# A change to a kernel

A Trainium2 kernel in raw Bass. Each change is traced through the code before it is run; then its result is given, and at the end why.

## The inputs

From the reference program:

~~~python
kernel_name = 'mk_decoder_preln_d2_seqx_r4_5f9f77'
~~~

The reference program's inputs, by name, type and shape:

~~~text
x: float32 [8, 112, 512]
ctx_2048: float32 [8, 375, 512]
mask_BxS2_ik0: int32 [8, 375]
mask_BxS2_bk0: bool [8, 375]
L0_attn_wq: float32 [512, 512]
L0_attn_bq: float32 [512]
L0_attn_wk: float32 [512, 512]
L0_attn_bk: float32 [512]
L0_attn_wv: float32 [512, 512]
L0_attn_bv: float32 [512]
L0_attn_wo: float32 [512, 512]
L0_attn_bo: float32 [512]
L0_xattn_Wq: float32 [512, 512]
L0_xattn_bq: float32 [512]
L0_xattn_Wk: float32 [512, 512]
L0_xattn_bk: float32 [512]
L0_xattn_Wv: float32 [512, 512]
L0_xattn_bv: float32 [512]
L0_xattn_Wo: float32 [512, 512]
L0_xattn_bo: float32 [512]
L0_xattn_ln_gamma: float32 [512]
L0_xattn_ln_beta: float32 [512]
L0_xattn_residual_scale: float32 []
L0_ffn_ln1_w: float32 [512]
L0_ffn_ln2_w: float32 [512]
L0_ffn_Wq: float32 [512, 4096]
L0_ffn_Wk: float32 [512, 512]
L0_ffn_Wv: float32 [512, 512]
L0_ffn_Wo: float32 [4096, 512]
L0_ffn_Wr: float32 [512, 32]
L0_ffn_expert_bias: float32 [32]
L0_ffn_Wg: float32 [32, 512, 256]
L0_ffn_Wu: float32 [32, 512, 256]
L0_ffn_Wd: float32 [32, 256, 512]
L0_ffn_Wsg: float32 [512, 256]
L0_ffn_Wsu: float32 [512, 256]
L0_ffn_Wsd: float32 [256, 512]
L1_attn_Wq: float32 [512, 512]
L1_attn_Wk: float32 [512, 512]
L1_attn_Wv: float32 [512, 512]
L1_attn_Wo: float32 [512, 512]
L1_attn_learnable_bias: float32 [32, 256]
L1_attn_softmax_offset: float32 [32]
L1_xattn_norm_w: float32 [512]
L1_xattn_wq: float32 [512, 512]
L1_xattn_wk: float32 [512, 512]
L1_xattn_wv: float32 [512, 512]
L1_xattn_wo: float32 [512, 512]
L1_xattn_wg: float32 [512, 512]
L1_ffn_w_gate: float32 [2048, 512]
L1_ffn_w_up: float32 [2048, 512]
L1_ffn_w_down: float32 [512, 2048]
~~~

## The kernel

This version passes the check below. Parts that the changes do not touch are left out, as marked.

~~~python
from collections import namedtuple
from contextlib import ExitStack, contextmanager
import numpy as np
import concourse.bass as bass
from concourse import mybir
F32 = mybir.dt.float32
F32R = mybir.dt.float32r
BF16 = mybir.dt.bfloat16
I32 = mybir.dt.int32
U8 = mybir.dt.uint8
ALU = mybir.AluOpType
ACT = mybir.ActivationFunctionType
AX_X = mybir.AxisListType.X
P = 128
B, S, D = 8, 112, 512
KC = D // P
T = B * S
NH = 2
HB = B // NH
HT = T // NH
# ... lines 21 to 26 left out
E_MOE, TOPK, EI = 32, 8, 256
NC = EI // P
NP_ = 3
# ... lines 30 to 35 stand in the diff
FFN = 2048
NG = 4
GQ = 8
PW = EW // NP_
CONSTS = {}
_at = 0
for _name, _w in (("ident", P), ("halves", 2), ("causal", S),
                  ("cos16", S), ("sin16", S), ("cos128", S), ("sin128", S), ("power", B)):
    CONSTS[_name] = (_at, _w)
    _at += _w
# ... lines 46 to 52 stand in the diff
ROWS = {}
_at = 0
for _name, _w in (("a_bv", D), ("a_bo", D), ("x_bv", D), ("x_bo", D), ("gamma", D), ("beta", D),
# ... lines 56 to 62 left out
def semaphores(nc, name):
    taken = []
    def sem(n):
        taken.append(nc.alloc_semaphore(f"{name}_{n}"))
        return taken[-1]
    yield sem
    nc.clear_and_free_semaphores(taken)
    nc.all_engine_barrier()
# ... lines 71 to 88 left out
def normalise(nc, g, name, src, kind, eps2=0.0, w=None, keep=None, early=None,
              first=False, ahead=()):
    with ExitStack() as ctx:
        def sb(n, shape):
            return ctx.enter_context(nc.sbuf_tensor(f"{name}_{n}", shape, F32))
        sem = ctx.enter_context(semaphores(nc, name))
# ... lines 95 to 97 left out
        stats = g.stats
# ... lines 99 to 104 left out
        stats_done, aggr_done, var_done, rstd_done, h_done = map(sem, ("stats", "aggr", "var", "rstd", "h"))
# ... lines 106 to 108 left out
        if early:
            early_in, early_hi, early_lo = map(sem, ("early_in", "early_hi", "early_lo"))
        block = ctx.enter_context(nc.Block())
        if early:
            @block.sync
            def _(sp):
                early.load(sp, early_in)
                for dst, src, arrived in ahead:
                    sp.dma_start(dst, src).then_inc(arrived, 16)
# ... lines 118 to 156 left out
        def _(pool):
            if kind != "rms":
                pool.wait_ge(var_done, 1)
                pool.tensor_tensor(rstd[:, :], var[:, :], g.const("power")[0:S, :], ALU.pow).then_inc(rstd_done, 1)
            if kind != "ln":
                pool.wait_ge(ms_done, 1)
                pool.tensor_tensor(rrms[:, :], ms[:, :], g.const("power")[0:S, :], ALU.pow).then_inc(rrms_done, 1)
            if early:
                early.split_low(pool, early_hi, early_lo)
# ... lines 166 to 181 left out
        def _(pe):
            for b in range(B):
                pe.wait_ge(ready, b + 1)
                if b >= 4:
                    pe.wait_ge(lo_done, b - 3)
                for k in range(KC):
                    t = pe.transpose(g.bank[b % 4][:, k * S:(k + 1) * S], y[:, b, k * P:(k + 1) * P],
                                     g.const("ident")[0:S, 0:S])
                t.then_inc(tr_done, 1)
# ... lines 191 to 194 left out
def project(nc, g, name, w_dram, M, out, weights, bias=None, scale=None, rope=None, value=None, also=None,
            early=None, meanwhile=None):
    with ExitStack() as ctx:
        def sb(n, shape, dt=F32):
            return ctx.enter_context(nc.sbuf_tensor(f"{name}_{n}", shape, dt))
        sem = ctx.enter_context(semaphores(nc, name))
# ... lines 201 to 205 left out
        if early:
            early_in, early_hi, early_lo = map(sem, ("early_in", "early_hi", "early_lo"))
# ... lines 208 to 221 left out
        block = ctx.enter_context(nc.Block())
# ... lines 223 to 391 left out
def self_attention(nc, g, name, x, qT, kT, v, heads, scale, bias, wo_dram, tables_dram, wo_bias=None, sink=None, bias_in=None,
                   halves=None):
    SG = heads // 16
# ... lines 395 to 397 left out
    with ExitStack() as ctx:
        def sb(n, shape, dt=F32):
            return ctx.enter_context(nc.sbuf_tensor(f"{name}_{n}", shape, dt))
        sem = ctx.enter_context(semaphores(nc, name))
# ... lines 402 to 420 left out
        block = ctx.enter_context(nc.Block())
# ... lines 422 to 428 left out
        def _(sp):
            sp.dma_start(wo[:, :, :], wo_dram).then_inc(wo_in, 16)
            sp.dma_start(tables[:, :], tables_dram).then_inc(tables_in, 16)
# ... lines 432 to 450 left out
        def _(act):
            def take_q(b):
                if b >= 2:
                    act.wait_ge(s_done, SG * (b - 1))
                for i in range(2):
                    act.activation(q_half[:, b % 2, i], qT[:, :, b * S:(b + 1) * S], ACT.Copy,
                                   scale=halves[:, i:i + 1]).then_inc(q_done, 1)
# ... lines 458 to 605 left out
def cross_attention(nc, g, name, x, qT, ctx_dram, context, w_hi, w_lo, wo_dram, kind, k_bias=None, v_bias=None,
# ... lines 607 to 610 left out
    with ExitStack() as ctx:
        def sb(n, shape, dt=F32):
            return ctx.enter_context(nc.sbuf_tensor(f"{name}_{n}", shape, dt))
        sem = ctx.enter_context(semaphores(nc, name))
# ... lines 615 to 628 left out
            stats = sb("stats", [S, 6])
# ... lines 630 to 641 left out
            one_row = sb("one_row", [P, S], BF16)
# ... lines 643 to 645 left out
        block = ctx.enter_context(nc.Block())
# ... lines 647 to 649 left out
        def _(sp):
            sp.dma_start(wo[:, :, :], wo_dram).then_inc(wo_in, 16)
            for b in range(1, B):
                if b > 1:
                    sp.wait_ge(c_lo_done, b - 1)
                sp.dma_start(c_raw[:, :, :], ctx_dram[b]).then_inc(c_in, 16)
# ... lines 656 to 760 left out
            def rows_of(b):
                dve.wait_ge(y_done, b + 1)
                if clip:
                    dve.scalar_tensor_tensor(y_rows[:, :], ps_y[0:S, :], norm.rs, norm.bo_rs,
                                             ALU.mult, ALU.add).then_inc(rows_done, 1)
                else:
                    dve.tensor_tensor(y_rows[:, :], ps_y[0:S, :], gate[:, b, :], ALU.mult).then_inc(rows_done, 1)
# ... lines 768 to 995 left out
def group_attention(nc, g, name, x2, q, kT, v, weights, wq_dram, wo_dram, rope, causal):
# ... lines 997 to 1001 left out
    scale = float(P) ** -0.5
    with ExitStack() as ctx:
        def sb(n, shape, dt=F32):
            return ctx.enter_context(nc.sbuf_tensor(f"{name}_{n}", shape, dt))
        sem = ctx.enter_context(semaphores(nc, name))
# ... lines 1007 to 1026 left out
        block = ctx.enter_context(nc.Block())
# ... lines 1028 to 1033 left out
        def unit_of(i):
            return i // UG, i // GQ % NH, i % GQ
# ... lines 1036 to 1319 left out
def moe(nc, g, name, x, x2, w, wr_dram, bias, consts_dram, w_dram, rows_dram, sums_dram):
    with ExitStack() as ctx:
        def sb(n, shape, dt=F32):
            return ctx.enter_context(nc.sbuf_tensor(f"{name}_{n}", shape, dt))
        sem = ctx.enter_context(semaphores(nc, name))
        mc = sb("consts", [P, NMCONST])
        y = sb("y", [S, B, D])
# ... lines 1327 to 1333 stand in the diff
        scT = sb("scT", [E_MOE, T])
        score = sb("score", [S, B, E_MOE])
        biased = sb("biased", [S, B, E_MOE])
        largest = sb("largest", [S, B, TOPK])
# ... lines 1338 to 1342 left out
        before = sb("before", [S, S], BF16)
        steps = sb("steps", [E_MOE, 2 * E_MOE], BF16)
        ones = sb("ones16", [S, S], BF16)
        over = sb("over", [E_MOE, T // P])
        nb = sb("nb", [E_MOE, 1])
        nb16 = sb("nb16", [E_MOE, P], BF16)
        first = sb("first", [S, E_MOE])
        key = sb("key", [S, B, E_MOE])
        place = sb("place", [S, B, TOPK])
        blk = sb("blk", [S, B, TOPK])
        row = sb("row", [S, B, TOPK])
# ... lines 1354 to 1360 stand in the diff
        idx = sb("idx", [P, NBC], I32)
        rows = sb("slot_rows", [P, 3, HR])
        zero = rows[:, 2, :]
        bT = sb("bT", [P, 2, KC, P])
        silu = sb("silu", [P, 2, EI])
        prod = sb("prod", [P, 2, EI])
        aT = sb("aT", [P, 2, NC, P])
        yb = sb("yb", [P, 2, D])
        ps_n, ps_r = g.bank[0:4], g.bank[4:6]
        ps_gu, ps_a, ps_d, ps_t = g.bank[0:2], g.bank[2], g.bank[3:5], g.bank[5:7]
        ps_c, ps_l = g.bank[5], g.bank[7]
        ps_pos = ps_c[0:S, 0:B * E_MOE].rearrange("p (b e) -> p b e", b=B)
        ps_cnt = ps_c[0:E_MOE, 256:258]
# ... lines 1374 to 1399 stand in the diff
            sp.dma_start(mc[:, :], consts_dram).then_inc(consts_in, 16)
# ... lines 1401 to 1432 stand in the diff
                                        ).then_inc(rows_in[n % 3], 16)
            def scatter(n):
                pool.wait_ge(yb_done, n + 1)
                if n >= 2:
                    pool.wait_ge(summed[n % 2], 16 * (n // 2))
                pool.indirect_dma_start(sums_dram[n % 2][:, :], bass.IndirectOffsetOnAxis(ap=idx[:, n:n + 1], axis=0),
                                        yb[:, n % 2, :], None, compute_op=ALU.add).then_inc(summed[n % 2], 16)
            pool.memset(zero, 0.0).then_inc(zero_set, 1)
# ... lines 1441 to 1443 left out
            for b in range(B):
                pool.tensor_tensor(x[:, b, :], x[:, b, :], x2[:, b, :], ALU.add).then_inc(x_done, 1)
            pool.wait_ge(idx_done, 2)
# ... lines 1447 to 1471 stand in the diff
                if u >= 2:
                    act.wait_ge(dn_done, u - 1)
                act.activation(aT[:, u % 2, :, 0:S], ps_a[:, u % 2 * EI:(u % 2 + 1) * EI]
                               .rearrange("p (c s) -> p c s", c=NC)[:, :, 0:S], ACT.Copy).then_inc(aT_done, 1)
# ... lines 1476 to 1482 stand in the diff
                act.wait_ge(tr_done, b + 1)
                act.activation(hT[:, :, b * S:(b + 1) * S],
                               ps_n[b % 4][:, 0:KC * S].rearrange("p (k s) -> p k s", k=KC), ACT.Copy).then_inc(hT_done, 1)
            for t in range(NH):
                act.wait_ge(sc_done, t + 1)
                act.activation(scT[:, t * HT:(t + 1) * HT], ps_r[t][0:E_MOE, 0:HT], ACT.Copy).then_inc(scT_done, 1)
# ... lines 1489 to 1525 stand in the diff
                                  ALU.add).then_inc(step, 1)
                dve.wait_ge(step, 1)
                for b in range(B):
                    dve.max(largest[:, b, :], biased[:, b, :]).then_inc(step, 1)
                for b in range(B):
                    dve.wait_ge(step, 2 + b)
                    dve.match_replace(replaced[:, b, :], largest[:, b, :], biased[:, b, :], NEG).then_inc(step, 1)
                dve.wait_ge(step, 1 + 2 * B)
# ... lines 1534 to 1541 left out
                dve.tensor_tensor(score[:, :, :], part[:, :, :], r_total[:, :].unsqueeze(2).broadcast_to([S, B, E_MOE]),
                                  ALU.mult).then_inc(step, 1)
            def count_blocks():
                dve.wait_ge(pos_done, 1)
                dve.tensor_copy(nb[:, :], ps_cnt[:, 0:1]).then_inc(nb_step, 1)
                dve.wait_ge(nb_step, 1)
                dve.tensor_scalar(over[:, :], mconst("blocks")[0:E_MOE], nb[:, 0:1], None, ALU.is_lt).then_inc(nb_step, 1)
                dve.wait_ge(nb_step, 2)
# ... lines 1550 to 1566 stand in the diff
                for b in range(B):
                    dve.max(place[:, b, :], key[:, b, :]).then_inc(key_step, 1)
                dve.wait_ge(key_step, 3 + B)
                dve.tensor_scalar(place[:, :, :], place[:, :, :], 1.0, None, ALU.subtract).then_inc(key_step, 1)
                dve.wait_ge(key_step, 4 + B)
                dve.tensor_scalar(blk[:, :, :], place[:, :, :], 1.0 / P, 0.498, ALU.mult, ALU.subtract).then_inc(key_step, 1)
                dve.wait_ge(key_step, 5 + B)
                dve.tensor_scalar(blk[:, :, :], blk[:, :, :], 12582912.0, 12582912.0, ALU.add, ALU.subtract
                                  ).then_inc(key_step, 1)
# ... lines 1576 to 1582 stand in the diff
                dve.wait_ge(list_done, B)
                dve.tensor_scalar(spare[:, :], ps_l[:, 0:NBC], 0.0, mconst("spare"), ALU.is_equal, ALU.mult
                                  ).then_inc(idx_done, 1)
                dve.wait_ge(idx_done, 1)
                dve.scalar_tensor_tensor(idx[:, :], ps_l[:, 0:NBC], -1.0, spare[:, :], ALU.add, ALU.add
                                         ).then_inc(idx_done, 1)
            for b in range(B):
                dve.bn_aggr(mv[:, b, :], g.stats[:, b, :]).then_inc(aggr_done, 1)
# ... lines 1591 to 1594 left out
            dve.memset(ones[:, :], 1.0).then_inc(c16_done, 1)
            dve.wait_ge(rrms_done, 1)
            for b in range(B):
                dve.scalar_tensor_tensor(y[:, b, :], x2[:, b, :], rrms[:, b:b + 1], w, ALU.mult, ALU.mult
                                         ).then_inc(y_done, 1)
# ... lines 1600 to 1605 stand in the diff
            prod_shared(1)
            add_shared(0)
            places()
# ... lines 1609 to 1635 stand in the diff
                dve.scalar_tensor_tensor(prod[:, u % 2, :], ps_gu[u % 2][:, EI:2 * EI],
# ... lines 1637 to 1648 stand in the diff
                                ).then_inc(aT_done, 1)
            for n in range(NBLK):
                prod_block(n)
# ... lines 1652 to 1669 stand in the diff
                for c in range(NC):
                    t = pe.transpose(ps_a[:, u % 2 * EI + c * P:u % 2 * EI + c * P + m], prod[0:m, u % 2, c * P:(c + 1) * P],
# ... lines 1672 to 1683 stand in the diff
                return o.then_inc(dn_done, 1)
# ... lines 1685 to 1696 stand in the diff
                o.then_inc(list_done, 1)
            for b in range(B):
                pe.wait_ge(y_done, b + 1)
# ... lines 1700 to 1706 left out
            for t in range(NH):
# ... lines 1708 to 1711 left out
                o.then_inc(sc_done, 1)
            for b in range(B):
                if b % HB == 0:
                    pe.wait_ge(scT_done, b // HB + 1)
                t = pe.transpose(g.bank[6][0:S, b * E_MOE:(b + 1) * E_MOE], scT[:, b * S:(b + 1) * S],
                                 g.const("ident")[0:E_MOE, 0:E_MOE])
            t.then_inc(sct_done, 1)
# ... lines 1719 to 1725 stand in the diff
                o = pe.matmul(ps_pos[:, b + 1:B, :], ones[:, :],
                              chosen[:, b, :].unsqueeze(1).broadcast_to([S, B - 1 - b, E_MOE]),
                              start=False, stop=(b == B - 2))
            for b in range(B):
                o = pe.matmul(ps_cnt, chosen[:, b, :], ones[:, 0:2], start=(b == 0), stop=(b == B - 1))
            o.then_inc(pos_done, 1)
            shared_down(0)
# ... lines 1733 to 1761 stand in the diff
                    pe.wait_ge(bT_done, n - 1)
# ... lines 1763 to 1811 stand in the diff
    with ExitStack() as ctx:
        def sb(n, shape, dt=F32):
            return ctx.enter_context(nc.sbuf_tensor(f"{name}_{n}", shape, dt))
        sem = ctx.enter_context(semaphores(nc, name))
        raw, w_hi, w_lo = weights
        silu = sb("silu", [P, NC, HT])
        prod = sb("prod", [P, NC, HT])
# ... lines 1819 to 1821 left out
        ps_g, ps_u, ps_d = g.bank[0:2], g.bank[2:4], g.bank[4:8]
# ... lines 1823 to 1825 left out
        block = ctx.enter_context(nc.Block())
# ... lines 1827 to 1839 left out
        def _(sp):
            def body(e, slot, first, last):
                if not first:
                    sp.wait_ge(lo_done, NP_ * e)
                    sp.dma_start(raw[:, :], w_dram[bass.ds(e, 1)].squeeze(0)).then_inc(raw_in, 16)
                if share is not None:
                    sp.wait_ge(sh_done, U * e + U)
                    sp.dma_start(share[:, slot, :],
                                 shares_dram[bass.ds(e, 1), :].squeeze(0).partition_broadcast(P)).then_inc(share_in[slot], 16)
            each_expert(sp, body)
# ... lines 1850 to 1922 left out
        def _(pe):
            def gate_up(e, slot, n):
# ... lines 1925 to 1933 left out
            def down(e, slot, t):
# ... lines 1935 to 1955 left out
def add_back(nc, g, name, x, acc, out=None):
    with semaphores(nc, name) as sem, nc.Block() as block:
        t_done, x_done, stored = map(sem, ("t", "x", "stored"))
        @block.tensor
        def _(pe):
            for b in range(B):
                if b >= 4:
                    pe.wait_ge(x_done, b - 3)
                for k in range(KC):
                    t = pe.transpose(g.bank[b % 4][0:S, k * P:(k + 1) * P], acc[:, k, b * S:(b + 1) * S], g.const("ident"))
                t.then_inc(t_done, 1)
        @block.vector
        def _(dve):
            for b in range(B):
                dve.wait_ge(t_done, b + 1)
                dve.tensor_tensor(x[:, b, :], g.bank[b % 4][0:S, :], x[:, b, :], ALU.add).then_inc(x_done, 1)
                if out is None:
                    dve.wait_ge(x_done, b + 1)
                    dve.bn_stats(g.stats[:, b, :], x[:, b, :])
        if out is not None:
            @block.sync
            def _(sp):
                for i in range(2):
                    sp.wait_ge(x_done, HB * (i + 1))
                    sp.dma_start(out[HB * i:HB * (i + 1)].rearrange("b s d -> s b d"), x[:, HB * i:HB * (i + 1), :]
                                 ).then_inc(stored, 16)
                sp.wait_ge(stored, 32)
@contextmanager
def transposed(nc, g, name):
    with nc.sbuf_tensor(f"{name}_hT_hi", [P, KC, T], F32R) as hi, nc.sbuf_tensor(f"{name}_hT_lo", [P, KC, T], F32R) as lo:
# ... lines 1986 to 1992 left out
def program(nc, a, out):
    with ExitStack() as ctx:
        def sb(n, shape, dt=F32):
            return ctx.enter_context(nc.sbuf_tensor(n, shape, dt))
        g = Shared()
        g.bank = [ctx.enter_context(nc.psum_tensor(f"bank{i}", [P, 512], F32)) for i in range(8)]
# ... lines 1999 to 2003 left out
        def row(n):
            at, width = ROWS[n]
            return rows0[:, at:at + width] if at < NROW0 else rows[:, at - NROW0:at - NROW0 + width]
        g.row = row
# ... lines 2008 to 2011 left out
        g.ones = sb("ones", [P, 32])
        g.stats = sb("stats", [S, B, 6])
        rs = sb("rs", [P, 1])
        m_rows = nc.dram_tensor("m_rows", (TROWS, HR), F32).ap()
        m_sums = [nc.dram_tensor(f"m_sum{i}", (TROWS, D), F32).ap() for i in range(2)]
        x_in = nc.alloc_semaphore("x_in")
        loaded = nc.alloc_semaphore("loaded")
        ready = nc.alloc_semaphore("ready")
        x_kv_in, x_ctx_in, y_kv_in, y_ctx_in, b_bias_in, y_mask_in = (
            nc.alloc_semaphore(n) for n in ("x_kv_in", "x_ctx_in", "y_kv_in", "y_ctx_in", "b_bias_in", "y_mask_in"))
# ... lines 2022 to 2026 left out
            def _(sp):
                sp.dma_start(x[:, :, :], a["x"].rearrange("b s d -> s b d")).then_inc(x_in, 16)
                sp.dma_start(consts[:, :], a["consts"]).then_inc(x_in, 16)
                sp.wait_ge(x_in, 32)
            @block.scalar
            def _(act):
                act.dma_start(pvec[:, :], a["pvec"]).then_inc(loaded, 16)
                act.dma_start(x_mask[:, :], a["x_mask"]).then_inc(loaded, 16)
                act.dma_start(y_mask[:, :], a["y_mask"]).then_inc(loaded, 16)
                act.wait_ge(x_in, 32)
                act.dma_start(rows0[:, :], a["rows"][0:NROW0].partition_broadcast(P)).then_inc(loaded, 16)
                act.dma_start(rows[:, :], a["rows"][NROW0:NROW].partition_broadcast(P)).then_inc(loaded, 16)
# ... lines 2039 to 2041 left out
                def _(dve):
                    dve.memset(g.ones[:, :], 1.0).then_inc(ready, 1)
                    dve.wait_ge(loaded, 16 * 5)
                    dve.tensor_scalar(x_high[:, :], x_mask[:, :], 0.5, 100.0, ALU.is_gt, ALU.mult).then_inc(ready, 1)
                    dve.tensor_copy(y_valid[:, :], y_mask[:, :]).then_inc(ready, 1)
                    dve.tensor_scalar(rs[:, :], g.row("res_scale"), 0.0, 0.3, ALU.max, ALU.min).then_inc(ready, 1)
                    dve.wait_ge(ready, 4)
                    dve.tensor_scalar(bo_rs[:, :], g.row("x_bo"), rs[:, 0:1], None, ALU.mult).then_inc(ready, 1)
                    dve.tensor_scalar(x_high[:, :], x_high[:, :], 50.0, None, ALU.subtract).then_inc(ready, 1)
# ... lines 2051 to 2053 left out
        def first_pair(w_dram, weights, reuses=False):
# ... lines 2055 to 2058 left out
        def expert_weights(st, name):
            return (st.enter_context(nc.sbuf_tensor(f"{name}_raw", [P, EW], F32)),
                    st.enter_context(nc.sbuf_tensor(f"{name}_w_hi", [P, 2, EW], F32R)),
                    st.enter_context(nc.sbuf_tensor(f"{name}_w_lo", [P, 2, EW], F32R)))
# ... lines 2063 to 2098 left out
        with nc.sbuf_tensor("f_x2", [S, B, D], F32) as x2:
            with ExitStack() as st:
# ... lines 2101 to 2105 left out
                with transposed(nc, g, "f"):
                    normalise(nc, g, "f_norm", x, "ln_rms", eps2=1e-5, w=g.row("ln1_w")[0:S], keep=x2,
                              early=first_pair(a["f_wk"], weights))
                    project(nc, g, "f_k", a["f_wk"], NG, kT, weights, rope=rope, value=(a["f_wv"], v, NG, P, None),
                            early=first_pair(a["f_wq"][0], weights, reuses=True))
                    with nc.sbuf_tensor("f_q", [P, GQ, T], F32) as q:
# ... lines 2112 to 2118 stand in the diff
            v = st.enter_context(nc.sbuf_tensor("b_v", [S, B, 2 * D], F32))
            bias = st.enter_context(nc.sbuf_tensor("b_bias", [S, 32, S], F32))
            with transposed(nc, g, "b"), ExitStack() as w:
                weights = weight_pair(w, "b")
                y_mask_row = w.enter_context(nc.sbuf_tensor("y_mask_row", [P, B * S2], U8))
# ... lines 2124 to 2173 left out
def packed(i):
# ... lines 2175 to 2186 left out
        at = np.arange(P) % half
# ... lines 2188 to 2195 left out
        to = np.arange(P)
# ... lines 2197 to 2202 left out
    def put_m(name, v):
        m[:v.shape[0], MCONSTS[name][0]:MCONSTS[name][0] + v.shape[1]] = v
    at = np.arange(P)
    put_m("count", np.tile(at[None, :], (P, 1)).astype(np.float32))
    put_m("before", (at[:S, None] < at[None, :S]).astype(np.float32))
    put_m("steps", np.concatenate([at[:E_MOE, None] < at[None, :E_MOE], at[:E_MOE, None] <= at[None, :E_MOE]],
                                  axis=1).astype(np.float32))
# ... lines 2210 to 2215 stand in the diff
         "norm_w": "L1_xattn_norm_w", "expert_bias": "L0_ffn_expert_bias", "offset": "L1_attn_softmax_offset",
         "res_scale": "L0_xattn_residual_scale"}
    order = np.arange(32).reshape(2, 2, 4, 2).transpose(0, 2, 1, 3).reshape(-1)
    o["rows"] = np.concatenate([np.reshape(i[r[n]][order] if n == "offset" else i[r[n]], -1) for n in ROWS])
    o["pvec"] = np.concatenate([i[n].reshape(KC, P).T for n in ("L0_attn_bq", "L0_attn_bk", "L0_xattn_bq", "L0_xattn_bk")],
# ... lines 2221 to 2263 left out
~~~

## The check

Each version is built for the chip and then run in the instruction-level simulator with its race detector on. The run must end, and the outputs must be finite and agree with the reference within bounds. A version can fail by a data race, a semaphore race, a deadlock, NaN or inf, wrong values, a read of memory that it has not written, or a refusal by the build. The simulator fills memory that was never written with NaN and refuses most reads of bytes that still belong to an earlier tile.

## Change 1, to the kernel above

~~~diff
--- before.py
+++ after.py
@@ -30,6 +30,7 @@
 NBLK = B * S * TOPK // P + E_MOE - 1
 NBC = NBLK + NBLK % 2
 RING = 4
+FRONT = 5
 TROWS = (T // P + 1) * P
 HR = D + E_MOE
 EW = 2 * KC * EI + NC * D
@@ -46,7 +47,8 @@
 NCONST = _at
 MCONSTS = {}
 _at = 0
-for _name, _w in (("count", P), ("before", S), ("steps", 2 * E_MOE), ("blocks", T // P), ("token", B), ("spare", 1)):
+for _name, _w in (("count", P), ("before", S), ("steps", 2 * E_MOE), ("blocks", T // P), ("token", B), ("spare", 1),
+                  ("id", 2), ("own", E_MOE)):
     MCONSTS[_name] = (_at, _w)
     _at += _w
 NMCONST = _at
@@ -1327,7 +1329,7 @@
         hT = sb("hT", [P, KC, T])
         wr = sb("wr", [P, KC, E_MOE])
         shared = sb("shared", [P, EW])
-        ring = sb("ring", [P, RING * EW])
+        ring = sb("ring", [P, (RING + 1) * EW])
         mv = sb("mv", [S, B, 2])
         ms = sb("ms", [S, B])
         rrms = sb("rrms", [S, B])
@@ -1354,7 +1356,17 @@
         ended = sb("ended", [E_MOE, 1])
         past = sb("past", [E_MOE, NBC], BF16)
         etab = sb("etab", [1, NBC], I32)
+        used = sb("used", [E_MOE, 1])
+        used16 = sb("used16", [E_MOE, 2], BF16)
+        rank = sb("rank", [E_MOE, 1])
+        ranked = sb("ranked", [E_MOE, E_MOE], BF16)
+        id16 = sb("id16", [E_MOE, 2], BF16)
+        ended16 = sb("ended16", [E_MOE, 2], BF16)
+        rtab = sb("rtab", [1, NBC], I32)
+        order = sb("order", [1, E_MOE], I32)
         ends = sb("ends", [1, E_MOE], I32)
+        to_slot = sb("to_slot", [1, E_MOE])
+        slots_at = sb("slots_at", [1, E_MOE], I32)
         one_row = sb("one_row", [S, 4, TOPK, P], F32R)
         one_blk = sb("one_blk", [S, 4, TOPK, NBC], F32R)
         spare = sb("spare", [P, NBC])
@@ -1374,26 +1386,37 @@
         ps_start = ps_c[0:S, 260:260 + 2 * E_MOE]
         ps_end = ps_c[0:E_MOE, 328:330]
         ps_etab = ps_c[0:E_MOE, 332:332 + NBC]
+        ps_rank = ps_c[0:E_MOE, 420:422]
+        ps_rtab = g.bank[6][0:2, 0:NBC]
+        ps_order = g.bank[6][0:2, 96:96 + E_MOE]
+        ps_ends = g.bank[6][0:2, 128:128 + E_MOE]
+        ps_used = g.bank[6][0:2, 160:160 + E_MOE]
         def mconst(n):
             return mc[:, MCONSTS[n][0]:MCONSTS[n][0] + MCONSTS[n][1]]
         (consts_in, wr_in, shared_in, ring_in, rows_set, tail_set, share_set, sums_set) = map(sem, (
             "consts_in", "wr_in", "shared_in", "ring_in", "rows_set", "tail_set", "share_set", "sums_set"))
-        spare_set, x_out = sem("spare_set"), sem("x_out")
+        sum_in = [sem("sum_in0"), sem("sum_in1")]
         rows_in = [sem(f"rows_in{i}") for i in range(3)]
         summed = [sem(f"summed{i}") for i in range(2)]
         (zero_set, c16_done, aggr_done, sq_done, ms_done, rrms_done, y_done, tr_done, hT_done, x_done) = map(sem, (
             "zero", "c16", "aggr", "sq", "ms", "rrms", "y", "tr", "hT", "x"))
-        (sc_done, scT_done, sct_done, sig_done, step, pos_done, nb_step, start_done, key_step, etab_mm, etab_done,
+        (sc_done, scT_done, sct_done, sig_done, step, pos_done, nb_step, start_done, key_step, etab_done,
          or_done, list_done, idx_done) = map(sem, (
-             "sc", "scT", "sct", "sig", "step", "pos", "nb_step", "start", "key_step", "etab_mm", "etab", "or",
+             "sc", "scT", "sct", "sig", "step", "pos", "nb_step", "start", "key_step", "etab", "or",
              "list", "idx"))
         (gu_done, silu_done, prod_done, at_done, aT_done, dn_done, add_done) = map(sem, (
             "gu", "silu", "prod", "at", "aT", "dn", "add"))
         (bt_done, bT_done, yb_done) = map(sem, ("bt", "bT", "yb"))
+        (tab_step, rank_mm, tab_mm, tabs_done, ob_done, row_done, first_sum, total_sum) = map(sem, (
+            "tab_step", "rank_mm", "tab_mm", "tabs", "ob", "row", "first_sum", "total_sum"))
         block = ctx.enter_context(nc.Block())
         STEP_MASK = 2 * B + 2
         STEP_SHARE = 2 * B + 6
-        NU = B + NBLK
+        LAST = (NBLK - 1) % 2
+        def unit_of(b):
+            return b if b < FRONT else NBLK + b
+        def added_by(u):
+            return min(u + 1, FRONT) + max(u - FRONT - NBLK + 1, 0)
         @block.sync
         def _(sp):
             sp.dma_start(wr[:, :, :], wr_dram).then_inc(wr_in, 16)
@@ -1401,32 +1424,39 @@
             sp.dma_start(shared[:, :], w_dram[E_MOE]).then_inc(shared_in, 16)
             sp.wait_ge(zero_set, 1)
             sp.dma_start(rows_dram[T:TROWS, :], zero).then_inc(tail_set, 16)
-            sp.dma_start(sums_dram[0][T:TROWS, :], zero[:, 0:D]).then_inc(spare_set, 16)
-            sp.dma_start(sums_dram[1].rearrange("(a p) d -> p a d", p=P),
-                         zero[:, 0:D].unsqueeze(1).broadcast_to([P, TROWS // P, D])).then_inc(sums_set, 16)
-            for e in range(RING):
-                if e:
-                    sp.wait_ge(ring_in, 16 * e)
-                sp.dma_start(ring[:, e * EW:(e + 1) * EW], w_dram[e]).then_inc(ring_in, 16)
+            for i in range(2):
+                sp.dma_start(sums_dram[i].rearrange("(a p) d -> p a d", p=P),
+                             zero[:, 0:D].unsqueeze(1).broadcast_to([P, TROWS // P, D])).then_inc(sums_set, 16)
             for b in range(B):
                 sp.wait_ge(y_done, b + 1)
                 sp.dma_start(rows_dram[b * S:(b + 1) * S, 0:D], y[:, b, :]).then_inc(rows_set, 16)
             sp.wait_ge(step, STEP_SHARE)
             sp.dma_start(rows_dram[0:T, D:HR].rearrange("(b s) e -> s b e", b=B), score[:, :, :]).then_inc(share_set, 16)
-            for b in range(B):
-                sp.wait_ge(add_done, b + 1)
-                sp.dma_start(sums_dram[0][b * S:(b + 1) * S, :], x[:, b, :]).then_inc(x_out, 16)
-            sp.wait_ge(etab_done, 2)
-            for e in range(RING, E_MOE):
-                last = sp.value_load(ends[0:1, e - RING:e - RING + 1], min_val=0, max_val=NBLK)
-                sp.wait_ge(ring_in, 16 * e)
-                sp.wait_ge(dn_done, last + B)
-                sp.dma_start(ring[:, e % RING * EW:(e % RING + 1) * EW], w_dram[e]).then_inc(ring_in, 16)
+            sp.wait_ge(tabs_done, 4)
+            for r in range(E_MOE):
+                if r >= RING:
+                    last = sp.value_load(ends[0:1, r - RING:r - RING + 1], min_val=0, max_val=NBLK)
+                expert = sp.value_load(order[0:1, r:r + 1], min_val=0, max_val=E_MOE - 1)
+                at = sp.value_load(slots_at[0:1, r:r + 1], min_val=0, max_val=RING * EW)
+                if r:
+                    sp.wait_ge(ring_in, 16 * r)
+                if r >= RING:
+                    sp.wait_ge(dn_done, last + FRONT)
+                sp.dma_start(ring[:, bass.ds(at, EW)], w_dram[bass.ds(expert, 1)].squeeze(0)).then_inc(ring_in, 16)
+            sp.wait_ge(ring_in, 16 * E_MOE)
+            for i, into in ((1 - LAST, y), (LAST, x2)):
+                sp.wait_ge(summed[i], 16 * ((NBLK + 1 - i) // 2))
+                if i == LAST:
+                    sp.wait_ge(x_done, B)
+                for h in range(B // 2):
+                    sp.dma_start(into[:, 2 * h:2 * h + 2, :],
+                                 sums_dram[i][2 * h * S:2 * (h + 1) * S, :].rearrange("(b s) d -> s b d", b=2)
+                                 ).then_inc(sum_in[i], 16)
         @block.gpsimd
         def _(pool):
             def gather(n):
                 if n >= 3:
-                    pool.wait_ge(prod_done, B + n - 2)
+                    pool.wait_ge(prod_done, FRONT + n - 2)
                     pool.wait_ge(bt_done, n - 2)
                 pool.indirect_dma_start(rows[:, n % 3, :], None, rows_dram[:, :],
                                         bass.IndirectOffsetOnAxis(ap=idx[:, n:n + 1], axis=0)
@@ -1447,25 +1477,20 @@
             pool.wait_ge(rows_set, 16 * B)
             pool.wait_ge(tail_set, 16)
             pool.wait_ge(share_set, 16)
-            pool.wait_ge(spare_set, 16)
-            pool.wait_ge(sums_set, 16)
+            pool.wait_ge(sums_set, 32)
             for n in range(3):
                 gather(n)
             for n in range(NBLK):
                 if n + 3 < NBLK:
                     gather(n + 3)
-                if n == 1:
-                    pool.wait_ge(x_out, 16 * B)
                 if n:
                     scatter(n - 1)
             scatter(NBLK - 1)
-            for i in range(2):
-                pool.wait_ge(summed[i], 16 * ((NBLK + 1 - i) // 2))
         @block.scalar
         def _(act):
             def silu_of(u):
                 act.wait_ge(gu_done, u + 1)
-                m = S if u < B else P
+                m = P if FRONT <= u < FRONT + NBLK else S
                 act.activation(silu[0:m, u % 2, :], ps_gu[u % 2][0:m, 0:EI], ACT.Silu).then_inc(silu_done, 1)
             def collect_a(u):
                 act.wait_ge(at_done, u + 1)
@@ -1476,7 +1501,7 @@
             def collect_rows(n):
                 act.wait_ge(bt_done, n + 1)
                 if n >= 2:
-                    act.wait_ge(gu_done, B + n - 1)
+                    act.wait_ge(gu_done, FRONT + n - 1)
                 act.activation(bT[:, n % 2], ps_t[n % 2][:, :].rearrange("p (k s) -> p k s", k=KC),
                                ACT.Copy).then_inc(bT_done, 1)
             for b in range(B):
@@ -1489,37 +1514,53 @@
             act.wait_ge(sct_done, 1)
             act.activation(score[:, :, :], g.bank[6][0:S, 0:B * E_MOE].rearrange("p (b e) -> p b e", b=B),
                            ACT.Sigmoid).then_inc(sig_done, 1)
+            def weigh_blocks(b):
+                act.wait_ge(ob_done, b + 1)
+                act.activation(one_blk[:, b % 4], one_blk[:, b % 4].bitcast(F32), ACT.Copy,
+                               scale=mconst("token")[0:S, b:b + 1]).then_inc(or_done, 1)
             silu_of(0)
-            for b in range(B):
-                if b + 1 < B:
-                    silu_of(b + 1)
-                collect_a(b)
+            silu_of(1)
+            collect_a(0)
+            silu_of(2)
+            collect_a(1)
+            silu_of(3)
+            collect_a(2)
+            weigh_blocks(0)
+            weigh_blocks(1)
+            silu_of(4)
+            collect_a(3)
+            for b in range(2, B):
+                weigh_blocks(b)
+            collect_a(4)
             collect_rows(0)
             for n in range(NBLK):
-                silu_of(B + n)
+                silu_of(FRONT + n)
                 if n + 1 < NBLK:
                     collect_rows(n + 1)
+            for b in range(FRONT, B):
+                silu_of(unit_of(b))
+                collect_a(unit_of(b))
         @block.vector
         def _(dve):
             def prod_shared(b):
-                dve.wait_ge(silu_done, b + 1)
-                if b >= 2:
-                    dve.wait_ge(at_done, b - 1)
-                dve.tensor_tensor(prod[0:S, b % 2, :], ps_gu[b % 2][0:S, EI:2 * EI], silu[0:S, b % 2, :],
+                u = unit_of(b)
+                dve.wait_ge(silu_done, u + 1)
+                if u >= 2:
+                    dve.wait_ge(at_done, u - 1)
+                dve.tensor_tensor(prod[0:S, u % 2, :], ps_gu[u % 2][0:S, EI:2 * EI], silu[0:S, u % 2, :],
                                   ALU.mult).then_inc(prod_done, 1)
             def add_shared(b):
-                dve.wait_ge(dn_done, b + 1)
+                u = unit_of(b)
+                dve.wait_ge(dn_done, u + 1)
                 dve.wait_ge(x_done, b + 1)
-                dve.tensor_tensor(x[:, b, :], ps_d[b % 2][0:S, :], x[:, b, :], ALU.add).then_inc(add_done, 1)
+                dve.tensor_tensor(x[:, b, :], ps_d[u % 2][0:S, :], x[:, b, :], ALU.add).then_inc(add_done, 1)
             def rows_of(b):
                 if b >= 4:
                     dve.wait_ge(list_done, b - 3)
                 dve.tensor_tensor(one_blk[:, b % 4], mconst("count")[0:S, 0:NBC].unsqueeze(1).broadcast_to([S, TOPK, NBC]),
-                                  blk[:, b, :].unsqueeze(2).broadcast_to([S, TOPK, NBC]), ALU.is_equal)
-                for j in range(TOPK):
-                    o = dve.tensor_scalar(one_row[:, b % 4, j, :], mconst("count")[0:S], row[:, b, j:j + 1],
-                                          mconst("token")[0:S, b:b + 1], ALU.is_equal, ALU.mult)
-                o.then_inc(or_done, 1)
+                                  blk[:, b, :].unsqueeze(2).broadcast_to([S, TOPK, NBC]), ALU.is_equal).then_inc(ob_done, 1)
+                dve.tensor_tensor(one_row[:, b % 4], mconst("count")[0:S].unsqueeze(1).broadcast_to([S, TOPK, P]),
+                                  row[:, b, :].unsqueeze(2).broadcast_to([S, TOPK, P]), ALU.is_equal).then_inc(row_done, 1)
             def choose():
                 dve.wait_ge(sig_done, 1)
                 dve.tensor_tensor(biased[:, :, :], score[:, :, :], bias.unsqueeze(1).broadcast_to([S, B, E_MOE]),
@@ -1550,17 +1591,23 @@
                 dve.tensor_reduce(nb[:, :], over[:, :], AX_X, ALU.add).then_inc(nb_step, 1)
                 dve.wait_ge(nb_step, 3)
                 dve.tensor_copy(nb16[:, :], nb[:, :].broadcast_to([E_MOE, P])).then_inc(nb_step, 1)
+                dve.tensor_scalar(used[:, :], nb[:, :], 0.5, None, ALU.is_gt).then_inc(tab_step, 1)
+                dve.tensor_scalar(used16[:, :], nb[:, :].broadcast_to([E_MOE, 2]), 0.5, None, ALU.is_gt).then_inc(tab_step, 1)
             def places():
                 dve.wait_ge(start_done, 1)
                 dve.tensor_scalar(first[:, :], ps_start[:, 0:E_MOE], float(P), 1.0, ALU.mult, ALU.add).then_inc(key_step, 1)
-                dve.tensor_copy(ends[:, :], ps_start[0:1, E_MOE:2 * E_MOE]).then_inc(etab_done, 1)
                 dve.tensor_copy(ended[:, :], ps_end[:, 0:1]).then_inc(nb_step, 1)
+                dve.tensor_copy(ended16[:, :], ps_end[:, 0:2]).then_inc(tab_step, 1)
+                dve.tensor_copy(rank[:, :], ps_rank[:, 0:1]).then_inc(tab_step, 1)
                 dve.wait_ge(key_step, 1)
                 dve.tensor_tensor(key[:, :, :], ps_pos, first[:, :].unsqueeze(1).broadcast_to([S, B, E_MOE]),
                                   ALU.add).then_inc(key_step, 1)
                 dve.wait_ge(nb_step, 5)
                 dve.tensor_scalar(past[:, :], mconst("count")[0:E_MOE, 0:NBC], ended[:, 0:1], None,
                                   ALU.is_ge).then_inc(nb_step, 1)
+                dve.wait_ge(tab_step, 4)
+                dve.tensor_scalar(ranked[:, :], mconst("count")[0:E_MOE, 0:E_MOE], rank[:, 0:1], used[:, 0:1],
+                                  ALU.is_equal, ALU.mult).then_inc(tab_step, 1)
                 dve.wait_ge(key_step, 2)
                 dve.tensor_tensor(key[:, :, :], key[:, :, :], chosen[:, :, :], ALU.mult).then_inc(key_step, 1)
                 dve.wait_ge(key_step, 3)
@@ -1576,7 +1623,15 @@
                 dve.wait_ge(key_step, 6 + B)
                 dve.scalar_tensor_tensor(row[:, :, :], blk[:, :, :], -float(P), place[:, :, :], ALU.mult, ALU.add
                                          ).then_inc(key_step, 1)
-                dve.wait_ge(etab_mm, 1)
+                dve.wait_ge(tab_mm, 1)
+                dve.tensor_scalar(to_slot[:, :], ps_used[0:1, :], float(EW), None, ALU.mult).then_inc(tab_step, 1)
+                dve.tensor_copy(order[:, :], ps_order[0:1, :]).then_inc(tabs_done, 1)
+                dve.tensor_copy(ends[:, :], ps_ends[0:1, :]).then_inc(tabs_done, 1)
+                dve.wait_ge(tab_step, 6)
+                dve.tensor_tensor(to_slot[:, :], to_slot[:, :], mconst("own")[0:1, :], ALU.mult).then_inc(tab_step, 1)
+                dve.tensor_scalar(rtab[:, :], ps_rtab[0:1, :], float(E_MOE - 1), None, ALU.min).then_inc(tabs_done, 1)
+                dve.wait_ge(tab_step, 7)
+                dve.tensor_scalar(slots_at[:, :], to_slot[:, :], float(RING * EW), None, ALU.add).then_inc(tabs_done, 1)
                 dve.tensor_scalar(etab[:, :], ps_etab[0:1, :], float(E_MOE - 1), None, ALU.min).then_inc(etab_done, 1)
                 dve.wait_ge(key_step, 7 + B)
             def indices():
@@ -1600,6 +1655,7 @@
             dve.wait_ge(consts_in, 16)
             dve.tensor_copy(before[:, :], mconst("before")[0:S]).then_inc(c16_done, 1)
             dve.tensor_copy(steps[:, :], mconst("steps")[0:E_MOE]).then_inc(c16_done, 1)
+            dve.tensor_copy(id16[:, :], mconst("id")[0:E_MOE]).then_inc(c16_done, 1)
             choose()
             prod_shared(0)
             count_blocks()
@@ -1609,27 +1665,21 @@
             prod_shared(2)
             add_shared(1)
             rows_of(0)
+            rows_of(1)
             prod_shared(3)
             add_shared(2)
-            rows_of(1)
             rows_of(2)
+            rows_of(3)
+            rows_of(4)
             prod_shared(4)
             add_shared(3)
-            rows_of(3)
-            rows_of(4)
-            prod_shared(5)
-            add_shared(4)
             rows_of(5)
             rows_of(6)
             rows_of(7)
-            prod_shared(6)
-            add_shared(5)
             indices()
-            prod_shared(7)
-            add_shared(6)
-            add_shared(7)
+            add_shared(4)
             def prod_block(n):
-                u = B + n
+                u = FRONT + n
                 expert = dve.value_load(etab[0:1, n:n + 1], min_val=0, max_val=E_MOE - 1)
                 dve.wait_ge(silu_done, u + 1)
                 dve.wait_ge(at_done, u - 1)
@@ -1637,12 +1687,12 @@
                                          rows[:, n % 3, bass.ds(expert + D, 1)], silu[:, u % 2, :],
                                          ALU.mult, ALU.mult).then_inc(prod_done, 1)
             def collect_y(n):
-                dve.wait_ge(dn_done, B + n + 1)
+                dve.wait_ge(dn_done, FRONT + n + 1)
                 if n >= 2:
                     dve.wait_ge(summed[n % 2], 16 * (n // 2))
-                dve.tensor_copy(yb[:, n % 2, :], ps_d[(B + n) % 2][:, :]).then_inc(yb_done, 1)
+                dve.tensor_copy(yb[:, n % 2, :], ps_d[(FRONT + n) % 2][:, :]).then_inc(yb_done, 1)
             def collect_block(n):
-                u = B + n
+                u = FRONT + n
                 dve.wait_ge(at_done, u + 1)
                 dve.wait_ge(dn_done, u - 1)
                 dve.tensor_copy(aT[:, u % 2], ps_a[:, u % 2 * EI:(u % 2 + 1) * EI].rearrange("p (c s) -> p c s", c=NC)
@@ -1652,18 +1702,46 @@
                 if n:
                     collect_y(n - 1)
                 collect_block(n)
+            def add_first(b):
+                dve.wait_ge(add_done, b + 1)
+                dve.tensor_tensor(x[:, b, :], x[:, b, :], y[:, b, :], ALU.add).then_inc(first_sum, 1)
+            def add_last(b):
+                dve.wait_ge(sum_in[LAST], 16 * (b // 2 + 1))
+                dve.wait_ge(first_sum, b + 1)
+                dve.tensor_tensor(x[:, b, :], x[:, b, :], x2[:, b, :], ALU.add).then_inc(total_sum, 1)
+                dve.wait_ge(total_sum, b + 1)
+                dve.bn_stats(g.stats[:, b, :], x[:, b, :])
             collect_y(NBLK - 1)
+            prod_shared(5)
+            dve.wait_ge(sum_in[1 - LAST], 16 * (B // 2))
+            for b in range(FRONT):
+                add_first(b)
+            add_shared(5)
+            prod_shared(6)
+            add_first(5)
+            for b in range(3):
+                add_last(b)
+            prod_shared(7)
+            add_last(3)
+            add_shared(6)
+            add_first(6)
+            add_last(4)
+            add_last(5)
+            add_shared(7)
+            add_first(7)
+            add_last(6)
+            add_last(7)
         @block.tensor
         def _(pe):
             def gate_up(u, lhs, weights):
-                m = S if u < B else P
+                m = P if FRONT <= u < FRONT + NBLK else S
                 if u >= 2:
                     pe.wait_ge(prod_done, u - 1)
                 for k in range(KC):
                     o = pe.matmul(ps_gu[u % 2][0:m, :], lhs(k), weights(2 * EI * k), start=(k == 0), stop=(k == KC - 1))
                 o.then_inc(gu_done, 1)
             def turn_a(u):
-                m = S if u < B else P
+                m = P if FRONT <= u < FRONT + NBLK else S
                 pe.wait_ge(prod_done, u + 1)
                 if u >= 2:
                     pe.wait_ge(aT_done, u - 1)
@@ -1672,12 +1750,12 @@
                                      g.const("ident")[0:m, 0:m])
                 t.then_inc(at_done, 1)
             def down(u, weights):
-                m = S if u < B else P
+                m = P if FRONT <= u < FRONT + NBLK else S
                 pe.wait_ge(aT_done, u + 1)
                 if u >= 2:
-                    pe.wait_ge(add_done, min(u - 1, B))
-                if u >= B + 2:
-                    pe.wait_ge(yb_done, u - B - 1)
+                    pe.wait_ge(add_done, added_by(u - 2))
+                if u >= FRONT + 2:
+                    pe.wait_ge(yb_done, min(u - FRONT - 1, NBLK))
                 for c in range(NC):
                     o = pe.matmul(ps_d[u % 2][0:m, :], aT[:, u % 2, c, 0:m], weights(2 * KC * EI + c * D),
                                   start=(c == 0), stop=(c == NC - 1))
@@ -1685,12 +1763,13 @@
             def shared_w(at):
                 return shared[:, at:at + D]
             def shared_up(b):
-                gate_up(b, lambda k: hT[:, k, b * S:(b + 1) * S], shared_w)
+                gate_up(unit_of(b), lambda k: hT[:, k, b * S:(b + 1) * S], shared_w)
             def shared_down(b):
-                turn_a(b)
-                down(b, shared_w)
+                turn_a(unit_of(b))
+                down(unit_of(b), shared_w)
             def lists(b):
                 pe.wait_ge(or_done, b + 1)
+                pe.wait_ge(row_done, b + 1)
                 for j in range(TOPK):
                     o = pe.matmul(ps_l[:, 0:NBC], one_row[:, b % 4, j, :], one_blk[:, b % 4, j, :],
                                   start=(b == 0 and j == 0), stop=(b == B - 1 and j == TOPK - 1))
@@ -1719,7 +1798,7 @@
             pe.wait_ge(shared_in, 16)
             shared_up(0)
             shared_up(1)
-            pe.wait_ge(c16_done, 3)
+            pe.wait_ge(c16_done, 4)
             pe.wait_ge(step, STEP_MASK)
             pe.matmul(ps_pos, before[:, :], chosen[:, :, :], start=True, stop=False)
             for b in range(B - 1):
@@ -1733,29 +1812,30 @@
             shared_up(2)
             pe.wait_ge(nb_step, 4)
             pe.matmul(ps_start, nb16[:, 0:S], steps[:, :], start=True, stop=True)
-            pe.matmul(ps_end, steps[:, E_MOE:2 * E_MOE], nb16[:, 0:2], start=True, stop=True).then_inc(start_done, 1)
+            pe.matmul(ps_end, steps[:, E_MOE:2 * E_MOE], nb16[:, 0:2], start=True, stop=True)
+            pe.wait_ge(tab_step, 2)
+            pe.matmul(ps_rank, steps[:, 0:E_MOE], used16[:, :], start=True, stop=True).then_inc(start_done, 1)
             shared_down(1)
             pe.wait_ge(nb_step, 6)
-            pe.matmul(ps_etab, ones[0:E_MOE, 0:E_MOE], past[:, :], start=True, stop=True).then_inc(etab_mm, 1)
+            pe.wait_ge(tab_step, 5)
+            pe.matmul(ps_etab, ones[0:E_MOE, 0:E_MOE], past[:, :], start=True, stop=True)
+            pe.matmul(ps_rtab, used16[:, :], past[:, :], start=True, stop=True)
+            pe.matmul(ps_order, id16[:, :], ranked[:, :], start=True, stop=True)
+            pe.matmul(ps_ends, ended16[:, :], ranked[:, :], start=True, stop=True)
+            pe.matmul(ps_used, ones[0:E_MOE, 0:2], ranked[:, :], start=True, stop=True).then_inc(tab_mm, 1)
             shared_up(3)
             shared_down(2)
             lists(0)
+            lists(1)
             shared_up(4)
             shared_down(3)
-            lists(1)
             lists(2)
-            shared_up(5)
-            shared_down(4)
             lists(3)
             lists(4)
-            shared_up(6)
-            shared_down(5)
             lists(5)
             lists(6)
             lists(7)
-            shared_up(7)
-            shared_down(6)
-            shared_down(7)
+            shared_down(4)
             def turn_rows(n):
                 pe.wait_ge(rows_in[n % 3], 16 * (n // 3 + 1))
                 if n >= 2:
@@ -1763,49 +1843,28 @@
                 for k in range(KC):
                     t = pe.transpose(ps_t[n % 2][:, k * P:(k + 1) * P], rows[:, n % 3, k * P:(k + 1) * P], g.const("ident"))
                 t.then_inc(bt_done, 1)
-            pe.wait_ge(etab_done, 2)
+            pe.wait_ge(tabs_done, 4)
+            pe.wait_ge(etab_done, 1)
             turn_rows(0)
             slots = []
             for n in range(NBLK):
-                expert = pe.value_load(etab[0:1, n:n + 1], min_val=0, max_val=E_MOE - 1)
-                slot = pe.snap(expert % RING * EW)
+                rank_now = pe.value_load(rtab[0:1, n:n + 1], min_val=0, max_val=E_MOE - 1)
+                slot = pe.snap(rank_now % RING * EW)
                 slots.append(slot)
-                pe.wait_ge(ring_in, expert * 16 + 16)
+                pe.wait_ge(ring_in, rank_now * 16 + 16)
                 pe.wait_ge(bT_done, n + 1)
-                gate_up(B + n, lambda k: bT[:, n % 2, k, :], lambda at: ring[:, bass.ds(slot + at, D)])
+                gate_up(FRONT + n, lambda k: bT[:, n % 2, k, :], lambda at: ring[:, bass.ds(slot + at, D)])
                 if n + 1 < NBLK:
                     turn_rows(n + 1)
                 if n:
-                    down(B + n - 1, lambda at: ring[:, bass.ds(slots[n - 1] + at, D)])
-                turn_a(B + n)
-            down(B + NBLK - 1, lambda at: ring[:, bass.ds(slots[NBLK - 1] + at, D)])
-def sum_back(nc, g, name, x, sums_dram):
-    with ExitStack() as ctx:
-        t = ctx.enter_context(nc.sbuf_tensor(f"{name}_t", [S, B, D], F32))
-        sem = ctx.enter_context(semaphores(nc, name))
-        x_in = [sem(f"x_in{h}") for h in range(B // 2)]
-        t_in = [sem(f"t_in{h}") for h in range(B // 2)]
-        added = sem("added")
-        block = ctx.enter_context(nc.Block())
-        def pair(ap, h):
-            return ap[2 * h * S:2 * (h + 1) * S, :].rearrange("(b s) d -> s b d", b=2)
-        @block.sync
-        def _(sp):
-            for h in range(B // 2):
-                sp.dma_start(x[:, 2 * h:2 * h + 2, :], pair(sums_dram[0], h)).then_inc(x_in[h], 16)
-        @block.scalar
-        def _(act):
-            for h in range(B // 2):
-                act.dma_start(t[:, 2 * h:2 * h + 2, :], pair(sums_dram[1], h)).then_inc(t_in[h], 16)
-        @block.vector
-        def _(dve):
-            for b in range(B):
-                if b % 2 == 0:
-                    dve.wait_ge(x_in[b // 2], 16)
-                    dve.wait_ge(t_in[b // 2], 16)
-                dve.tensor_tensor(x[:, b, :], x[:, b, :], t[:, b, :], ALU.add).then_inc(added, 1)
-                dve.wait_ge(added, b + 1)
-                dve.bn_stats(g.stats[:, b, :], x[:, b, :])
+                    down(FRONT + n - 1, lambda at: ring[:, bass.ds(slots[n - 1] + at, D)])
+                turn_a(FRONT + n)
+            down(FRONT + NBLK - 1, lambda at: ring[:, bass.ds(slots[NBLK - 1] + at, D)])
+            shared_up(FRONT)
+            for b in range(FRONT, B):
+                if b + 1 < B:
+                    shared_up(b + 1)
+                shared_down(b)
 def experts(nc, g, name, w_dram, E, acc, weights, shares_dram=None):
     U = NH * NC
     DT = NH * KC
@@ -2112,7 +2171,6 @@
                         group_attention(nc, g, "f_att", x2, q, kT, v, weights, a["f_wq"], a["f_wo"], rope, causal)
             moe(nc, g, "m", x, x2, g.row("ln2_w")[0:S], a["m_wr"], g.row("expert_bias")[0:S], a["m_consts"],
                 a["m_w"], m_rows, m_sums)
-        sum_back(nc, g, "m_add", x, m_sums)
         y_bias = ctx.enter_context(nc.sbuf_tensor("y_bias", [P, B * S2], BF16))
         with ExitStack() as st:
             qk = st.enter_context(nc.sbuf_tensor("b_qk", [P, 2 * KC, T], F32))
@@ -2210,6 +2268,8 @@
     put_m("blocks", np.tile(np.arange(T // P)[None, :] * P, (P, 1)).astype(np.float32))
     put_m("token", at[:, None] + 1.0 + S * np.arange(B)[None, :])
     put_m("spare", at[:, None] + T + 1.0)
+    put_m("id", np.tile(at[:, None], (1, 2)).astype(np.float32))
+    put_m("own", np.tile((np.arange(E_MOE) % RING - RING)[None, :], (P, 1)).astype(np.float32))
     o["m_consts"] = m
     r = {"a_bv": "L0_attn_bv", "a_bo": "L0_attn_bo", "x_bv": "L0_xattn_bv", "x_bo": "L0_xattn_bo",
          "gamma": "L0_xattn_ln_gamma", "beta": "L0_xattn_ln_beta", "ln1_w": "L0_ffn_ln1_w", "ln2_w": "L0_ffn_ln2_w",
~~~

### Trace

1. Hunks in order.
   - Constants: `FRONT = 5`; `mc` gains `id` and `own`.
   - `ring` gets a fifth slot. New tiles: `used`, `used16`, `rank`, `ranked`, `id16`, `ended16`, `rtab`, `order`, `to_slot`, `slots_at`.
   - New PSUM regions: `ps_rank` in bank 5, and four regions in bank 6.
   - Semaphores: `sum_in[0..1]` replace `spare_set` and `x_out`; `tab_step`, `rank_mm`, `tab_mm`, `tabs_done`, `ob_done`, `row_done`, `first_sum`, `total_sum` are new; `etab_mm` goes.
   - SP: both sum buffers are zeroed, ring loads go by rank, and final sums are loaded into `y` and `x2`.
   - Pool: counts use `FRONT`; the final waits go.
   - ACT: `weigh_blocks`, and shared units 5 to 7 move after the blocks.
   - DVE: rank tables, split lists, `add_first`, `add_last`.
   - PE: table matmuls, rank-based slots, moved shared units.
   - `sum_back` and its call go; host constants are added.

2. Sizes. NBLK = 8·112·8/128 + 31 = 87, NBC = 88, EW = 3072 floats. The ring grows 12288 bytes to 61440 per partition. Large printed tiles (x, x2, y, hT, shared, ring, one_row, one_blk, scT, bT, slot_rows, yb and others) come to roughly 190 KB, before program-level rows and masks whose widths or lifetimes are left out. The total cannot be formed, so a space refusal stays possible but unshown.

3. Are the new table operands written first? `used` and `used16` follow `nb_step` 3 and raise `tab_step` to 2, which PE awaits before `ps_rank`. `ended16` and `rank` make 4, awaited before `ranked` (5). PE waits 5, `nb_step` 6 and, earlier, `c16_done` 4, which covers `id16`. `to_slot` makes 6 and its product 7, each awaited. `tabs_done` receives order, ends, rtab and slots_at: 4, which SP and PE both await. Matmul shapes agree: `id16` [32,2] against `ranked` [32,32] gives [2,32]. Values up to 87 are exact in bf16.

4. Can bank 6 collide? The Sigmoid reads it before `sig_done`, and the DVE chain through `step` precedes these matmuls. `turn_rows(1)` writes bank 6 only after `pe.wait_ge(tabs_done, 4)`. For bank 5, `turn_rows(0)` also waits `etab_done` 1. Closed.

5. Slot mapping. For a used rank r, `own` is r%4−4, so the address is (r%4)·EW. For an unused rank `ps_used` is 0, so the address is 4·EW, ending at 5·EW, inside the ring. Unused ranks load expert 0 there. For r = 4 SP waits `dn_done` ≥ ends[0]+5, the last reader of slot 0. PE waits `ring_in` ≥ 16·(rank+1), and SP waits 16·r before each load, so only one ring DMA is in flight. Padding blocks clamp rank at 31 and meet 512, which is reached. A rank-31 slot read on padding holds slot 3 data or an older expert's; spare rows have zero share written by `tail_set`. Is slot 3 always written? With at least four used experts it is; a routing of 896 tokens to 8 distinct experts each uses at least 8. Closed.

6. Front schedule, hunting a cycle. PE `lists(0)`, `lists(1)` need `or_done` 2. ACT gives these after `collect_a(2)` and before `silu_of(4)`; DVE gives `ob_done` 2 after `add_shared(1)`. `rows_of(4)` waits `list_done` 1, already obtainable. `rows_of(6)` waits 3: PE reaches `lists(2)` after `shared_down(3)`, which needs `prod_done` 4 and ACT's `collect_a(3)`, both reachable. `shared_down(4)` follows `lists(7)`, and `add_shared(4)` follows `indices()`. No cycle. `one_blk` is rewritten in place by ACT after `ob_done`, then PE waits both `or_done` and `row_done`.

7. Tail schedule. `unit_of(5)` = 92. `down(92)` waits `added_by(90)` = 5 and `yb_done` min(86,87) = 86, the release of block 85, the previous user of `ps_d[0]`. `down(94)` waits `added_by(92)` = 6. `shared_up(5)`, `shared_up(6)` need `prod_done` 91 and 92, both from blocks. `shared_down(5)` needs 93 from `prod_shared(5)`. DVE blocks first on `sum_in[1]`, which depends only on SP, Pool and blocks. `prod_shared(7)` comes before `add_shared(6)`, and PE issues `shared_up(7)` before `shared_down(6)`. No cycle.

8. Final sums. LAST = 86%2 = 0. SP waits `summed[1]` ≥ 16·43 (odd blocks 1 to 85) and `summed[0]` ≥ 16·44 (even blocks 0 to 86). Both are final totals. Is `y` free? Its stores completed by `rows_set` 128 before the gathers, and PE's reads precede the whole chain. `x2` is also read by Pool's additions, covered by `sp.wait_ge(x_done, B)`. Closed.

9. How are the arrivals counted? SP runs `for h in range(B // 2): sp.dma_start(into[:, 2 * h:2 * h + 2, :], ...).then_inc(sum_in[i], 16)`. Four DMAs go out on one semaphore with no wait between. For `y`, DVE waits `16 * (B // 2)` = 64, the full total: every DMA has landed.

10. For `x2`, DVE runs `dve.wait_ge(sum_in[LAST], 16 * (b // 2 + 1))`: 16 for b = 0, 1; 32 for 2, 3; 48 for 4, 5; 64 only for 6, 7. At the first wait all four DMAs may be in flight. The Trainium skill's DMA page says each participating engine posts its own +1, and that when two DMAs in flight share one semaphore, a later DMA's early completions can fill an earlier one's count. Each access here has slowest dim 112, so k = 16 on each side. The value 16 can be 12 from h = 0 plus 4 from h = 1, with part of `x2[:, 0:2, :]` not landed.

11. Does anything else order it? Could the preceding `first_sum` wait help? It counts DVE's own sums over `y`. `total_sum` is also DVE's own. `add_shared` waits concern PE. The SP queue gives no completion order across 16 engines by the same page. Nothing holds DMA h = 1 back until h = 0 completes, so the wait for 16 can be met by different increments. The removed `sum_back` had one semaphore per pair, `x_in[h]` and `t_in[h]`, each waited at its own 16; the change folds them into one per sum buffer.

12. Other shared counts: `sums_set` has two DMAs in flight and is waited at 32, its total; `rows_set` at 128, its total. `ring_in` is serialised. These are sound, leaving `sum_in[0]` alone.

13. Weighing. The tables, ring and both schedules close. Space is unresolved because its lines are absent. The defect found is structural: partial thresholds 16, 32 and 48 on `sum_in[LAST]` with four unserialised DMAs. It should be met at `add_last(0)`, as a semaphore race rather than a plain data race, since the wait itself is ambiguous. Forecast: the race detector rejects that wait.

Verdict before the run: it fails with a semaphore race (chance of passing: 12 in 100).

### Result

The version failed with a semaphore race.

~~~text
SemaphoreRace: DVE (I-16552) waits for semaphore $117 m_sum_in0 >= 16, which can be met by SP (I-12879) (incremented it to 16) and also by SP (I-12882) (incremented it to 64): on hardware the wait may pass after either.
~~~

## Trying a fix

Step 10 found it: m_sum_in0 is `sum_in[LAST]`, LAST = 0, and the DVE wait for 16 is `add_last`'s first. The SP increments to 16 and 64 belong to its four unserialised loads into `x2`. Each pair needs its own semaphore, which keeps the loads overlapping.

~~~diff
--- before.py
+++ after.py
@@ -1396,5 +1396,5 @@
         (consts_in, wr_in, shared_in, ring_in, rows_set, tail_set, share_set, sums_set) = map(sem, (
             "consts_in", "wr_in", "shared_in", "ring_in", "rows_set", "tail_set", "share_set", "sums_set"))
-        sum_in = [sem("sum_in0"), sem("sum_in1")]
+        sum_in = [[sem(f"sum_in{i}_{h}") for h in range(B // 2)] for i in range(2)]
         rows_in = [sem(f"rows_in{i}") for i in range(3)]
         summed = [sem(f"summed{i}") for i in range(2)]
@@ -1452,5 +1452,5 @@
                     sp.dma_start(into[:, 2 * h:2 * h + 2, :],
                                  sums_dram[i][2 * h * S:2 * (h + 1) * S, :].rearrange("(b s) d -> s b d", b=2)
-                                 ).then_inc(sum_in[i], 16)
+                                 ).then_inc(sum_in[i][h], 16)
         @block.gpsimd
         def _(pool):
@@ -1707,5 +1707,5 @@
                 dve.tensor_tensor(x[:, b, :], x[:, b, :], y[:, b, :], ALU.add).then_inc(first_sum, 1)
             def add_last(b):
-                dve.wait_ge(sum_in[LAST], 16 * (b // 2 + 1))
+                dve.wait_ge(sum_in[LAST][b // 2], 16)
                 dve.wait_ge(first_sum, b + 1)
                 dve.tensor_tensor(x[:, b, :], x[:, b, :], x2[:, b, :], ALU.add).then_inc(total_sum, 1)
@@ -1714,5 +1714,6 @@
             collect_y(NBLK - 1)
             prod_shared(5)
-            dve.wait_ge(sum_in[1 - LAST], 16 * (B // 2))
+            for h in range(B // 2):
+                dve.wait_ge(sum_in[1 - LAST][h], 16)
             for b in range(FRONT):
                 add_first(b)
~~~

Each of the eight semaphores now receives one DMA's 16, so a wait for 16 has only one source and covers exactly the pair that is read. The four waits for `y` still cover all of it. Six more semaphores are taken; number 117 in the message leaves room under 256. No tile grows and no order changes, so no cycle is added. The remaining risk is a later fault in the tail or wrong values that the stop hid. Chance of passing: 88 in 100.

The patched version passed the check.

The pass confirms that the four patched hunks together close the race, and that no further fault was hidden in the check's run; the patched version was not run on a chip. The patch cures the fault: each semaphore counts a single load. All four loads of a buffer still overlap, and nothing of the change is given up. For `y` the single full count of 64 was already sound, so its split is uniformity, not a repair.

## Why change 1 failed

For a wait for at least a count of DMA increments, an increment that it does not count is safe only if ordered after the wait or after the increments that the wait counts. The Trainium skill's DMA page supplies the rest: engines finish independently. Before the change `x_in[h]` and `t_in[h]` kept each pair apart. A chip would be harmed too: `add_last(0)` could add bytes of `x2[:, 0:2, :]` that have not landed.

The trace in hindsight. The trace's forecast was right. Step 10 decided it, with step 9 counting the DMAs and step 11 excluding any other order.

Step 5 is false in "Padding blocks clamp rank at 31 and meet 512": `ps_rtab` sums `used16` over `past`, so a padding block gets the number U of used experts, with min(U, 31) applied. Its wait is 16·(min(U, 31)+1), which is 512 only for U of 31 or 32; the slot need not be slot 3.

Step 7 is false in "DVE blocks first on `sum_in[1]`": `prod_shared(5)` comes before it and waits for `silu_done` 93.

Step 11 has two slips that do not change its conclusion. The `first_sum` wait is not "preceding": in `add_last` it comes after the wait on `sum_in[LAST]`. The `add_shared` waits concern not only PE, since `dve.wait_ge(x_done, b + 1)` waits for Pool's additions.

Step 2 left space open because of left-out lines; the failing version was built and run, which settles it.

To carry over. Where several DMAs share one semaphore, check each wait below the full total: every DMA that the wait does not count must be ordered after the wait or after the increments that the wait counts. Otherwise, wait for the sum of all that may be in flight, or give each its own semaphore.
